# A change to a kernel

A Trainium2 kernel in raw Bass for eight cores. Each change is traced through the code before it is run; then its result is given, and at the end why.

## The inputs

From the reference program:

~~~python
kernel_name = 'mk_recurrent_d2_jaxref_r8_78a5b9'
~~~

The reference program's inputs, by name, type and shape, before any split over the cores:

~~~text
L0_attn_x: float32 [8, 512, 128]
L0_attn_in_proj_w: float32 [384, 128]
L0_attn_conv_w: float32 [256, 1, 4]
L0_attn_conv_b: float32 [256]
L0_attn_x_proj_w: float32 [128, 256]
L0_attn_dt_proj_w: float32 [256, 256]
L0_attn_dt_proj_b: float32 [256]
L0_attn_A_log: float32 [256, 64]
L0_attn_D: float32 [256]
L0_attn_out_proj_w: float32 [128, 256]
L0_ffn_in_proj_w: float32 [384, 128]
L0_ffn_in_proj_b: float32 [384]
L0_ffn_out_proj_w: float32 [128, 128]
L0_ffn_out_proj_b: float32 [128]
L0_ffn_ln1_g: float32 [128]
L0_ffn_ln1_b: float32 [128]
L0_ffn_ln2_g: float32 [128]
L0_ffn_ln2_b: float32 [128]
L0_ffn_w_group: float32 [128, 4]
L0_ffn_b_group: float32 [4]
L0_ffn_w_expert: float32 [4, 128, 2]
L0_ffn_b_expert: float32 [4, 2]
L0_ffn_w1: float32 [8, 128, 256]
L0_ffn_b1: float32 [8, 256]
L0_ffn_w2: float32 [8, 256, 128]
L0_ffn_b2: float32 [8, 128]
L1_attn_W_qkv: float32 [384, 128]
L1_attn_W_proj: float32 [128, 128]
L1_attn_b_proj: float32 [128]
L1_ffn_gate_w: float32 [15, 128]
L1_ffn_fc1_w: float32 [15, 256, 128]
L1_ffn_fc1_b: float32 [15, 256]
L1_ffn_geglu_mult: float32 [15, 128]
L1_ffn_fc2_w: float32 [15, 128, 128]
L1_ffn_fc2_b: float32 [15, 128]
L1_ffn_s_fc1_w: float32 [512, 128]
L1_ffn_s_fc1_b: float32 [512]
L1_ffn_s_geglu_mult: float32 [256]
L1_ffn_s_fc2_w: float32 [128, 256]
L1_ffn_s_fc2_b: float32 [128]
~~~

## The kernel

This version passes the check below. Parts that the changes do not touch are left out, as marked.

~~~python
from contextlib import ExitStack
from concourse import mybir
F32 = mybir.dt.float32
F32R = mybir.dt.float32r
ALU = mybir.AluOpType
ACT = mybir.ActivationFunctionType
AX = mybir.AxisListType.X
P = 128
CORES = 8
S = 512
T = S // P
H = 2
TH = T // H
SH = S // H
NH, HD = 16, 8
NG = NH // 4
DI = 256
E0, G0 = 8, 4
F0 = 256
E1, F1 = 15, 128
FS = 256
H1, HD1 = 4, 32
EPS = 1e-5
LN2 = 0.6931471805599453
SCALE = float(HD) ** -0.5
DECAY, GAIN = 0.9, 0.1
KS = 3 * HD
# ... lines 28 to 45 stand in the diff
           "gexp": 10, "expert": 11, "eexp": 12, "comb": 13, "cturn": 17, "cT": 18, "bias": 19}
POST_SLOTS = [1.5, 1.0]
POST0 = [ITEMS * (NG - 1) + OUTPUT + 3, ITEMS * (NI - 1) + OUTPUT + 3]
TAIL_AT = {"stats2": 0, "z2": 2, "gain": 3, "tanh": 4, "w": 5, "ws": 6, "stats3": 7, "xn1": 9, "turn4": 10, "xT1": 10,
           "logits1": 12, "lsub": 11, "lexp": 14}
GATE1_AT = {"lsum": 12, "score": 15, "top8": 17, "rep": 18, "mask": 18, "tsum": 19, "comb": 21, "cturn1": 23, "cT1": 23,
            "bias1": 27}
SPLIT1 = [ATT_END - 8 + 2 * i for i in range(1 + (E1 + 1) // 2)]
TAIL_SLOTS = [1.0, 1.5]
DOWN0 = 3
TAIL0 = [MOE0[0][-1] + 4, MOE0[1][-1] + 4]
GATE1 = [TAIL0[0] - 1, TAIL0[1] + 14]
RING, DOWN, ADD = 3, 5, 6
# ... lines 59 to 64 left out
class Uses:
    def __init__(self, made, read, names):
        self.made, self.read = made, read
        self.at = {n: i for i, n in enumerate(names)}
    def start(self, name):
        return self.at[name]
    def full(self, name):
        return self.at[name] + 1
class Steps:
    def __init__(self, sem, names):
        self.sem = sem
# ... lines 76 to 88 stand in the diff
        at.append((GATE1[h] + GATE1_AT["cturn1"], f"cT1_{h}"))
# ... lines 90 to 95 stand in the diff
V = {}
for _name, _width in VEC:
    V[_name] = sum(w for n, w in VEC[:len(V)])
NVEC = sum(w for _, w in VEC)
ROWS = ["ln1_g", "ln1_b", "ln2_g", "ln2_b", "gate_b", "bo", "bp", "sb"]
# ... lines 101 to 103 left out
TAIL = ["stats2", "moments2", "eps2", "rstd2", "z2", "gain", "bias", "tanh", "half", "w", "ws", "x_new",
        "stats3", "moments3", "eps3", "rstd3", "xn1"]
GATE1_STEPS = ["lmax", "lexp", "lsum", "lrec", "score", "top8", "top3", "rep", "mask", "tw", "tsum", "tsum_eps", "trec", "comb"]
FIN = ["gated", "w", "out"]
CONSTS = ["pad", "mhalf", "v_zero", "v_ones", "up", "bv_wide", "decay", "ebase", "lg", "m8v", "lv"]
SETUP = ["dt_half", "w_out0"]
def build(nc, d, out):
    with ExitStack() as ctx:
        def sb(name, shape, dt=F32):
            return ctx.enter_context(nc.sbuf_tensor(name, shape, dt))
        def sem(name):
            return ctx.enter_context(nc.semaphore(name))
        def flat(ap):
            return ap.rearrange("p a n -> p (a n)")
        w_k = sb("w_k", [P, NG, P])
        w_q = sb("w_q", [P, NG, P])
        w_v = sb("w_v", [P, P])
        w_in0 = sb("w_in0", [P, DI + P])
# ... lines 122 to 133 left out
        sfc2 = sb("sfc2", [P, 2, P])
# ... lines 135 to 148 left out
        xT = sb("xT", [P, S])
# ... lines 150 to 152 left out
        stack_a = sb("stack_a", [P, 2, S], F32R)
        qs = sb("qs", [P, NG, S], F32R)
        ks = sb("ks", [P, NG, S], F32R)
        qm = sb("qm", [P, 2, 4, SH], F32R)
        qx = sb("qx", [P, 2, 4, SH], F32R)
        v_aug = sb("v_aug", [P, T, NH, 32])
        nm = sb("nm", [P, 2, TH, 4])
        pad = sb("pad", [P, TH, P])
        probs = sb("probs", [P, 8, S])
# ... lines 162 to 165 left out
        up = sb("up", [P, 2, S + 3])
# ... lines 167 to 174 left out
        z1 = sb("z1", [P, TH, P])
# ... lines 176 to 211 left out
        bank = [ctx.enter_context(nc.psum_tensor(f"bank{i}", [P, S], F32)) for i in range(8)]
        ps_m, ps_t = bank[0:2], bank[2:4]
        ps_o, ps_a, ps_b, ps_c = bank[4:8]
        ps_g = bank[2:5]
        ps_y = bank[0:2]
# ... lines 217 to 220 left out
        w_in, w_val = sem("w_in"), sem("w_val")
# ... lines 222 to 224 left out
        w_lin1 = sem("w_lin1")
        w_ffn1 = sem("w_ffn1")
        ga = Uses(sem("ga_made"), sem("ga_read"), GA_USES)
        gb = Uses(sem("gb_made"), sem("gb_read"), GB_USES)
        gc = Uses(sem("gc_made"), sem("gc_read"), gc_uses())
# ... lines 230 to 239 stand in the diff
        s_made, s_read = sem("s_made"), sem("s_read")
        pieces = sem("pieces")
        t_made, exp_done = sem("t_made"), sem("exp_done")
        pv_done, ot_made = sem("pv_done"), sem("ot_made")
        rden_done = sem("rden_done")
# ... lines 245 to 249 left out
        z_made, z_sb, y_made, y_read = (sem(n) for n in ("z_made", "z_sb", "y_made", "y_read"))
# ... lines 251 to 255 left out
        scaled1 = sem("scaled1")
        out_sem = sem("out_sem")
        def col(name, i=0, n=P):
            return vec[0:n, V[name] + i:V[name] + i + 1]
        def wide(name, n):
            return vec[:, V[name]:V[name] + n]
# ... lines 262 to 286 left out
        def fc1_pair(i):
            return flat(fc1[:, 2 * i:min(2 * i + 2, E1), :])
        def fc1_pair_hi(i):
            t = (qs, ks)[i // NG]
            return t[:, i % NG, 0:2 * F1 * min(2, E1 - 2 * i)]
        def fc1_pair_lo(i):
            t = (qm, qx)[i // NG][:].rearrange("p a r n -> p (a r n)")
            lo = 4 * F1 * (i % NG)
            return t[:, lo:lo + 2 * F1 * min(2, E1 - 2 * i)]
        def unit_weights(u, i):
            if u < 2:
                lo = i * FS + u * P
                return stack_a[:, 0, lo:lo + P], stack_a[:, 1, lo:lo + P]
            e = u - 2
            lo = e % 2 * 2 * F1 + i * F1
            return fc1_pair_hi(e // 2)[:, lo:lo + F1], fc1_pair_lo(e // 2)[:, lo:lo + F1]
# ... lines 303 to 309 stand in the diff
        block = program.__enter__()
        @block.sync
        def _(sp):
            xr = d["x"].rearrange("b (t p) d -> b p t d", p=P)[0]
            sp.dma_start(half(x_all, 0), half(xr, 0)).then_inc(x_in[0], 16)
            sp.dma_start(w_k[:], d["w_k"]).then_inc(w_stack, 16)
            sp.dma_start(vec[:], d["vec"]).then_inc(w_vec, 16)
            sp.dma_start(w_in0[:], d["w_in0"]).then_inc(w_in, 16)
            sp.dma_start(w_v[:], d["w_v"]).then_inc(w_val, 16)
            for dst, name in ((w_o0, "w_o0"), (w_gate0, "w_gate0"), (b2, "b2"), (fb2, "fc2_b")):
                sp.dma_start(dst[:], d[name]).then_inc(w_early, 16)
            sp.dma_start(rows[:], d["rows"].partition_broadcast(P)).then_inc(w_early, 16)
            for dst, name in ((w_dt, "w_dt"), (w_out0, "w_out0")):
                sp.dma_start(dst[:], d[name]).then_inc(w_ssm, 16)
            for dst, name in ((w1, "w1"), (w2, "w2")):
                sp.dma_start(dst[:], d[name]).then_inc(w_moe0, 16)
            for dst, name in ((w_qkv1, "w_qkv1"), (w_proj1, "w_proj1"), (w_gate1, "w_gate1"), (block1, "block1")):
                sp.dma_start(dst[:], d[name]).then_inc(w_lin1, 16)
            for dst, name in ((sfc1, "sfc1"), (sfc2, "sfc2"), (fc1, "fc1"), (fc2, "fc2")):
                sp.dma_start(dst[:], d[name]).then_inc(w_ffn1, 16)
# ... lines 330 to 334 left out
        @block.tensor
        def _(pe):
            def turn(dst, src, n):
                for t in range(n):
                    mm = pe.transpose(dst[:, t * P:(t + 1) * P], src[:, t * P:(t + 1) * P], ident[:])
# ... lines 340 to 362 stand in the diff
                turn(ps_c, flat(pad), TH).then_inc(gc.made, 1)
            def scores(j):
                n, kt, rp = j // ITEMS, j % ITEMS // 2, j % 2
# ... lines 366 to 376 stand in the diff
                pe.wait_ge(exp_done, ITEMS * n + 2 * kt + 2)
                if n == 0 and kt == 0:
                    pe.wait_ge(v_read, 1)
                if n >= 1 and kt == 0:
                    pe.wait_ge(ot_made, n)
                for r in range(4):
                    mm = pe.matmul(ps_o[32 * r:32 * r + 32, 0:SH], v_aug[:, kt, 4 * g + r, :],
                                   probs[:, 2 * kt + r // 2, r % 2 * SH:(r % 2 + 1) * SH], start=(kt == 0), stop=(kt == T - 1))
                mm.then_inc(pv_done, 1)
            def ssm_at(s):
                for i in range(2):
                    if s == AT[f"z{i}"]:
# ... lines 389 to 394 stand in the diff
                        pe.matmul(ps_a[:], w_dt[:, 1, i * P:(i + 1) * P], uc[:, 1, :], start=False, stop=True).then_inc(ga.made, 1)
                if s == AT["p"]:
                    pe.wait_ge(ssm_gu, 2)
                    pe.wait_ge(setup.sem, setup.after("w_out0"))
                    pe.wait_ge(ga.read, ga.start("p"))
                    pe.matmul(ps_a[:], w_out0[:, 0, :], gu[:, 0, :], start=True, stop=False)
                if s == AT["p"] + SECOND:
                    pe.matmul(ps_a[:], w_out0[:, 1, :], gu[:, 1, :], start=False, stop=True).then_inc(ga.made, 1)
                if s == AT["res"]:
                    pe.wait_ge(ga.read, ga.start("res"))
                    pe.matmul(ps_a[:], w_in0[:, DI:DI + P], xT[:], start=True, stop=True).then_inc(ga.made, 1)
                if s == AT["s_turn"]:
                    pe.wait_ge(ga.read, ga.full("res"))
                    turn(ps_a, sT, T).then_inc(ga.made, 1)
            def post_at(h, p):
                c, ps = post[h], ps_b
# ... lines 411 to 416 stand in the diff
                    for t in range(TH):
                        mm = pe.matmul(ps[:, t * P:(t + 1) * P], o_nT[:, t * P:(t + 1) * P], w_o0[:], start=True, stop=True)
                    mm.then_inc(gb.made, 1)
                if p == POST_AT["turn2"]:
                    pe.wait_ge(c.sem, c.after("z"))
                    pe.wait_ge(gb.read, gb.start(f"turn2_{h}"))
                    turn(ps, flat(z1), TH).then_inc(gb.made, 1)
                if p == POST_AT["logits"]:
                    pe.wait_ge(gb.read, gb.start(f"logits_{h}"))
                    n = G0 + E0
                    for t in range(TH):
                        mm = pe.matmul(ps[:, n * t:n * (t + 1)], x1T[:, h, t * P:(t + 1) * P], w_gate0[:], start=True, stop=True)
                    mm.then_inc(gb.made, 1)
                if p == POST_AT["cturn"]:
                    pe.wait_ge(c.sem, c.after("second"))
                    pe.wait_ge(gb.read, gb.start(f"cturn_{h}"))
                    for t in range(TH):
                        mm = pe.transpose(ps[0:E0, t * P:(t + 1) * P], comb[:, h, t].rearrange("p g e -> p (g e)"), ident[:])
                    mm.then_inc(gb.made, 1)
                if p == POST_AT["bias"]:
                    pe.wait_ge(gb.read, gb.start(f"bias_{h}"))
                    for t in range(TH):
                        mm = pe.matmul(ps[:, t * P:(t + 1) * P], cT[:, h, t * P:(t + 1) * P], b2[:], start=True, stop=True)
                    mm.then_inc(gb.made, 1)
            def expert_up(h, e):
                k = h * E0 + e
                if e == 0:
# ... lines 444 to 455 stand in the diff
                mm.then_inc(z_made, 1)
            def expert_down(h, e):
                k = h * E0 + e
                pe.wait_ge(z_sb, 2 * (k + 1))
                if k == 0:
                    pe.wait_ge(s_read, ITEMS * NI)
                if k >= 2:
                    pe.wait_ge(y_read, k - 1)
                for t in range(TH):
                    for c in range(2):
                        mm = pe.matmul(ps_y[k % 2][:, t * P:(t + 1) * P], hz[:, k % 2, c, t * P:(t + 1) * P], w2[:, e, c, :],
                                       start=(c == 0), stop=(c == 1))
                mm.then_inc(y_made, 1)
# ... lines 469 to 473 left out
            def tail_at(h, p):
# ... lines 475 to 479 left out
                if p == TAIL_AT["logits1"]:
# ... lines 481 to 483 left out
                    for t in range(TH):
                        mm = pe.matmul(ps_a[:, E1 * t:E1 * (t + 1)], xT1[:, h, t * P:(t + 1) * P], w_gate1[:], start=True, stop=True)
                    mm.then_inc(ga.made, 1)
            def gate1_at(h, p):
                if p == GATE1_AT["cturn1"]:
                    pe.wait_ge(gate1[h].sem, gate1[h].after("comb"))
                    pe.wait_ge(gc.read, gc.start(f"cT1_{h}"))
                    for t in range(TH):
                        mm = pe.transpose(ps_c[0:E1, t * P:(t + 1) * P], comb1[:, TH * h + t, :], ident[:])
                    mm.then_inc(gc.made, 1)
                if p == GATE1_AT["bias1"]:
                    pe.wait_ge(gc.read, gc.start(f"bias1_{h}"))
                    for t in range(TH):
                        mm = pe.matmul(ps_c[:, t * P:(t + 1) * P], cT1[:, h, t * P:(t + 1) * P], fb2[:], start=True, stop=True)
                    mm.then_inc(gc.made, 1)
            def lin_at(h, p):
# ... lines 500 to 502 left out
                if p == LIN_AT["kv"]:
                    pe.wait_ge(gb.read, gb.start(f"lkv_{h}"))
                    for t in range(TH):
                        mm = pe.matmul(ps_b[:, 2 * P * t:2 * P * (t + 1)], xT1[:, h, t * P:(t + 1) * P], w_qkv1[:, P:3 * P],
                                       start=True, stop=True)
                    mm.then_inc(gb.made, 1)
            def lin_end_at(p):
                if p == LIN2_AT["vk"]:
                    pe.wait_ge(gb.read, gb.start("vk"))
                    pe.wait_ge(consts.sem, consts.after("lv"))
                    for t in range(T):
                        mm = pe.matmul(ps_b[:, 0:P + 1], lk[:, t, :], lv[:, t, 0:P + 1], start=(t == 0), stop=(t == T - 1))
                    mm.then_inc(gb.made, 1)
                for h in range(H):
                    if p == LIN2_AT["num"] + 2 * h:
                        pe.wait_ge(gb.read, gb.start(f"num_{h}"))
                        for t in range(TH):
                            n = P + H1
                            tt = TH * h + t
                            mm = pe.matmul(ps_b[:, n * t:n * (t + 1)], lqT[:, tt * P:(tt + 1) * P], kvx[:], start=True, stop=True)
# ... lines 523 to 527 left out
                    if p == LIN2_AT["pr"] + 2 * h:
                        pe.wait_ge(gc.read, gc.full(f"loT_{h}"))
                        pe.wait_ge(gb.read, gb.start(f"pr_{h}"))
                        for t in range(TH):
                            tt = TH * h + t
                            mm = pe.matmul(ps_b[:, t * P:(t + 1) * P], l_oT[:, tt * P:(tt + 1) * P], w_proj1[:], start=True, stop=True)
                        mm.then_inc(gb.made, 1)
            def unit_up(h, u):
# ... lines 536 to 550 left out
                for i, at in ((1, 0), (0, SH)):
# ... lines 552 to 555 left out
                    mm = pe.matmul(o, lo, xh, start=False, stop=True)
                mm.then_inc(gx_made, 1)
            def unit_down(h, u):
# ... lines 559 to 565 left out
                for t in range(TH):
                    mm = pe.matmul(ps_y[k % 2][:, t * P:(t + 1) * P], a1[:, k % RING, t * P:(t + 1) * P], w, start=True, stop=True)
                mm.then_inc(y1_made, 1)
# ... lines 569 to 573 left out
            pe.wait_ge(consts.sem, consts.after("pad"))
            for i in range(WARM[0]):
                warm()
            pe.wait_ge(w_ident, 16)
            for h in range(H):
                pe.wait_ge(pre[h].sem, pre[h].after("xn"))
                pe.wait_ge(ga.read, ga.start(f"xT_{h}"))
                turn(ps_a, flat(half(xn, h)), TH).then_inc(ga.made, 1)
                for i in range(WARM[h + 1]):
# ... lines 583 to 597 stand in the diff
                if s < ITEMS * NI:
                    maxima(s)
                for n in range(NI):
                    for kt in range(T):
                        if s == ITEMS * n + WEIGHTED[kt]:
                            weighted(n, kt)
# ... lines 604 to 615 stand in the diff
                        shift(n)
                    if s == ITEMS * n + OUTPUT + 1:
                        pe.wait_ge(ot_made, n + 1)
                        pe.wait_ge(gc.read, gc.start(f"ot{n}"))
                        turn(ps_c, oT[:], TH).then_inc(gc.made, 1)
# ... lines 621 to 627 left out
                lin_end_at(s - LIN_END)
                ffn1(s)
        @block.scalar
        def _(act):
            a = nc.scalar
# ... lines 633 to 649 stand in the diff
                        act.wait_ge(ga.made, ga.full(f"z{i}"))
                        if i == 0:
# ... lines 652 to 663 stand in the diff
                        a.activation(tap[:, k % 2, :], up[:, i, j:j + S], ACT.Identity,
                                     scale=col("conv_w", 4 * i + j)).then_inc(conv_tap, 1)
                if s == AT["s_turn"] + 1:
                    act.wait_ge(ga.made, ga.full("s_turn"))
                    a.copy(flat(s_tok), ps_a[:]).then_inc(ga.read, 1)
            def post_at(h, p):
                c = post[h]
                if p == POST_AT["on_sb"]:
                    act.wait_ge(gb.made, gb.full(f"onT_{h}"))
                    a.copy(o_nT[:], ps_b[:, 0:SH]).then_inc(gb.read, 1)
                if p == POST_AT["x1"]:
                    act.wait_ge(gb.made, gb.full(f"turn2_{h}"))
                    a.activation(x1T[:, h, :], ps_b[:, 0:SH], ACT.Identity, bias=col("ln1_b"), scale=col("ln1_g")).then_inc(gb.read, 1)
# ... lines 677 to 685 left out
            def expert(h, e):
# ... lines 687 to 690 left out
                for c in range(2):
                    a.activation(hz[:, k % 2, c, :], ps_z(k)[:, SH * c:SH * (c + 1)], ACT.Relu,
                                 bias=col("b1", 2 * e + c)).then_inc(z_sb, 1)
# ... lines 694 to 696 left out
                    act.wait_ge(c.sem, c.after("bias"))
# ... lines 698 to 721 left out
            def unit(h, u):
# ... lines 723 to 726 left out
                bias = col("sfc1_b", 2 + u) if u < 2 else col("fc1_b", 2 * expert_of(u) + 1)
                a.activation(gel[:, k % RING, :], ps_g[k % RING][:, 0:SH], ACT.Gelu, bias=bias).then_inc(gelu_done, 1)
            def fin_at(h, p):
                if p == FIN_AT["tanh"]:
                    act.wait_ge(y1_read, UNITS * (h + 1))
                    if h == 1:
                        act.wait_ge(fin[0].sem, fin[0].after("w"))
                    a.activation(fth[:], half(acc1, h), ACT.Tanh, scale=0.5).then_inc(fin_th, 1)
            for h in range(H):
# ... lines 736 to 760 stand in the diff
                        act.wait_ge(pv_done, T * (n + 1))
                        if n >= 1:
                            act.wait_ge(gc.made, gc.full(f"ot{n - 1}"))
                        a.copy(oT[:], ps_o[:, 0:SH]).then_inc(ot_made, 1)
                for h in range(H):
                    post_at(h, post_step(h, s))
                if s == SPLIT1[0]:
                    act.wait_ge(ga.read, ga.full("k3"))
                    act.wait_ge(gb.read, gb.full("q3"))
                    act.wait_ge(w_ffn1, 16 * 4)
                    a.copy(stack_a[:, 0, :], sfc1[:]).then_inc(fc1_hi, 1)
                if s in SPLIT1[1:]:
                    i = SPLIT1.index(s) - 1
                    act.wait_ge(t_made, ITEMS * NI)
# ... lines 775 to 787 left out
        def _(dve):
            v = nc.vector
            def stats(src, i, lo, n, chain, names):
                for t in range(n):
                    ins = v.bn_stats(st6[:, i, lo + t], src[:, t])
                ins.then_inc(chain.sem, 1)
                dve.wait_ge(chain.sem, chain.after(names[0]))
                for t in range(n):
                    ins = v.bn_aggr(mv[:, i, lo + t], st6[:, i, lo + t])
                ins.then_inc(chain.sem, 1)
            def normal(dst, src, i, lo, n):
                for t in range(n):
# ... lines 800 to 813 stand in the diff
                dve.wait_ge(s_made, ITEMS * (n + 1))
                q = qs[:, g, SH * h:SH * (h + 1)]
                v.tensor_tensor(q, q.bitcast(F32), ps_c[:, 0:SH], ALU.add).then_inc(gc.read, 1)
            def ssm_at(s):
                for i in range(2):
                    if s == AT[f"z{i}"] + SECOND + 2:
                        dve.wait_ge(ga.read, ga.full(f"z{i}"))
                        dve.wait_ge(conv_add, 6)
                        v.scalar_tensor_tensor(out=gu[:, i, :], in0=th[:, i, :], scalar=3.0, in1=uc[:, i, :], op0=ALU.add,
                                               op1=ALU.mult).then_inc(ssm_gu, 1)
                if s == AT["p"] + SECOND + 1:
                    dve.wait_ge(ga.made, ga.full("p"))
                    dve.wait_ge(consts.sem, consts.after("decay"))
                    v.tensor_tensor_scan(scan[:], decay[:], ps_a[:], 0.0, ALU.mult, ALU.add).then_inc(ga.read, 1)
# ... lines 828 to 830 left out
            def outputs(n):
# ... lines 832 to 836 left out
                dst = half(o_n, h)[:, :, 32 * g:32 * (g + 1)].rearrange("p t (r d) -> p t r d", r=4)
# ... lines 838 to 892 left out
            def add_expert(h, e):
# ... lines 894 to 902 left out
                for t in range(TH):
                    sums = acc0[:, TH * h + t]
                    ins = v.scalar_tensor_tensor(out=sums, in0=ps_y[k % 2][:, t * P:(t + 1) * P],
# ... lines 906 to 949 left out
            def gate1_at(h, p):
# ... lines 951 to 966 left out
                if p == GATE1_AT["top8"]:
                    dve.wait_ge(c.sem, c.after("score"))
                    for t in range(TH):
                        ins = v.max(m8[:, t], lg[:, 2, t])
                    step("top8", ins)
                    v.tensor_copy(m8v[:, :, 0:3], m8[:, :, 0:3]).then_inc(c.sem, 1)
                if p == GATE1_AT["rep"]:
                    dve.wait_ge(c.sem, c.after("top3"))
                    for t in range(TH):
                        ins = v.match_replace(lg[:, 3, t], m8v[:, t], lg[:, 2, t], -2.0)
# ... lines 977 to 979 left out
                    step("mask", v.tensor_tensor(ex(4), ex(3), ex(2), ALU.not_equal))
# ... lines 981 to 1014 left out
            def unit(h, u):
# ... lines 1016 to 1020 left out
                bias = col("sfc1_b", u) if u < 2 else col("fc1_b", 2 * expert_of(u))
                v.scalar_tensor_tensor(out=a1[:, k % RING, :], in0=ps_g[k % RING][:, SH:S], scalar=bias, in1=gel[:, k % RING, :],
                                       op0=ALU.add, op1=ALU.mult).then_inc(a1_done, 1)
            def add_unit(h, u):
# ... lines 1025 to 1035 left out
                for t in range(TH):
                    sums = acc1[:, TH * h + t]
                    ins = v.scalar_tensor_tensor(out=sums, in0=ps_y[k % 2][:, t * P:(t + 1) * P],
# ... lines 1039 to 1041 left out
            def fin_at(h, p):
                c = fin[h]
                if p == FIN_AT["tanh"]:
                    dve.wait_ge(gb.read, gb.full(f"pr_{h}"))
                    dve.wait_ge(y1_read, UNITS * (h + 1))
                    v.tensor_tensor(fv[:], half(acc1, h), half(s1, h), ALU.mult).then_inc(c.sem, 1)
                if p == FIN_AT["gate"]:
                    dve.wait_ge(c.sem, c.after("gated"))
                    dve.wait_ge(fin_th, h + 1)
                    v.scalar_tensor_tensor(out=fw[:], in0=fth[:], scalar=1.0, in1=fv[:], op0=ALU.add, op1=ALU.mult).then_inc(c.sem, 1)
                    dve.wait_ge(c.sem, c.after("w"))
                    v.scalar_tensor_tensor(out=half(x_all, h), in0=fw[:], scalar=0.5, in1=half(x_all, h), op0=ALU.mult,
                                           op1=ALU.add).then_inc(c.sem, 1)
            for h in range(H):
                dve.wait_ge(x_in[h], 16)
                stats(half(x_all, h), 0, TH * h, TH, pre[h], ["stats"])
            for h in range(H):
# ... lines 1059 to 1074 stand in the diff
                    if s == ITEMS * n + OUTPUT + 2:
                        outputs(n)
                if s == AT["bo"] + 1:
                    dve.wait_ge(gc.made, gc.full("bo"))
                    v.tensor_tensor(bo_all[:], rows[:, ROWS.index("bo"), :], ps_c[:, 0:P], ALU.add).then_inc(gc.read, 1)
                if s == AT["tables"]:
                    dve.wait_ge(w_ssm, 16 * 2)
                    dve.wait_ge(w_early, 16 * 5)
                    v.tensor_scalar(vec[:, V["dt_half"]:V["dt_half"] + 2], vec[:, V["dt_b"]:V["dt_b"] + 2], -LN2, 0.5, ALU.add,
                                    ALU.mult).then_inc(setup.sem, 1)
                    v.tensor_scalar(w_out0[:], w_out0[:], 0.25 * GAIN, None, ALU.mult).then_inc(setup.sem, 1)
# ... lines 1086 to 1110 left out
        def _(pool):
            p = nc.gpsimd
            def rsqrt(i, lo, n, chain, names):
                pool.wait_ge(chain.sem, chain.after(names[0]))
                p.tensor_scalar(rstd[:, i, 0, lo:lo + n], mv[:, i, lo:lo + n, 1], EPS, None, ALU.add).then_inc(chain.sem, 1)
                pool.wait_ge(chain.sem, chain.after(names[1]))
                p.tensor_tensor(rstd[:, i, 1, lo:lo + n], rstd[:, i, 0, lo:lo + n], mhalf[:, 0:n], ALU.pow).then_inc(chain.sem, 1)
            p.memset(pad[:], 0.0).then_inc(consts.sem, 1)
            p.memset(mhalf[:], -0.5).then_inc(consts.sem, 1)
            p.memset(v_aug[:], 0.0).then_inc(consts.sem, 1)
            pool.wait_ge(consts.sem, consts.after("v_zero"))
            p.memset(v_aug[:, :, :, HD:HD + 1], 1.0).then_inc(consts.sem, 1)
            p.memset(up[:, :, 0:3], 0.0).then_inc(consts.sem, 1)
            pool.wait_ge(consts.sem, consts.after("mhalf"))
            for h in range(H):
                rsqrt(0, TH * h, TH, pre[h], ["moments", "eps"])
            pool.wait_ge(w_vec, 16)
            p.tensor_copy(bv_wide[:], col("bv").broadcast_to([P, P])).then_inc(consts.sem, 1)
# ... lines 1129 to 1135 stand in the diff
                p.tensor_tensor(qm[:, n % 2], q, wide("strip1", H1).unsqueeze(2).broadcast_to([P, 4, SH]),
                                ALU.mult).then_inc(qm_made, 1)
            def shift_pieces(n):
                pool.wait_ge(s_read, ITEMS * (n + 1))
                if n >= 1:
                    pool.wait_ge(gc.made, gc.full(f"shift{n - 1}"))
                else:
                    pool.wait_ge(consts.sem, consts.after("pad"))
                at = strips(pad[:])
                p.tensor_copy(at[:, :, :, KS].bitcast(F32R), nm[:, n % 2]).then_inc(pieces, 1)
                pool.wait_ge(pieces, 2 * n + 1)
                p.tensor_tensor(at[:, :, :, KS + 1], nm[:, n % 2], at[:, :, :, KS], ALU.subtract).then_inc(pieces, 1)
            def shifted(n):
                h, g = n // NG, n % NG
                pool.wait_ge(gc.read, gc.full(f"shift{n}"))
                if n >= 2:
                    pool.wait_ge(t_made, ITEMS * (n - 1))
                q = qs[:, g, SH * h:SH * (h + 1)].bitcast(F32).unsqueeze(1).broadcast_to([P, 2, SH])
                for rp in range(2):
                    one = vec[:, V["strip1"] + 2 * rp:V["strip1"] + 2 * rp + 2]
                    p.tensor_tensor(qx[:, n % 2, 2 * rp:2 * rp + 2, :], q, one.unsqueeze(2).broadcast_to([P, 2, SH]),
                                    ALU.mult).then_inc(qx_made, 1)
            def scale_down(lo, hi):
                p.tensor_tensor(fc2[:, lo:hi], fc2[:, lo:hi], vec[:, V["mult"] + lo:V["mult"] + hi].unsqueeze(2).broadcast_to([P, hi - lo, P]),
                                ALU.mult).then_inc(scaled1, 1)
            def conv_sum(k):
                i = k // 3
                pool.wait_ge(conv_first, 2)
                pool.wait_ge(conv_tap, k + 1)
                if k:
# ... lines 1166 to 1186 stand in the diff
            p.tensor_tensor(xnb[:], xn[:], bo_all[:].unsqueeze(1).broadcast_to([P, T, P]), ALU.add).then_inc(xnb_made, 1)
            p.memset(decay[:], DECAY).then_inc(consts.sem, 1)
            p.memset(ebase[:], 2.718281828459045).then_inc(consts.sem, 1)
# ... lines 1190 to 1208 stand in the diff
                pool.wait_ge(acc0_init, 2 * h + 1)
                p.tensor_tensor(half(acc0, h), half(acc0, h), row("ln1_b", TH), ALU.add).then_inc(acc0_init, 1)
            shift_pieces(6)
            rsqrt(1, 0, TH, post[0], ["moments1", "eps1"])
            shifted(6)
# ... lines 1214 to 1219 stand in the diff
            for h in range(H):
                rsqrt(2, TH * h, TH, tail[h], ["moments2", "eps2"])
                rsqrt(3, TH * h, TH, tail[h], ["moments3", "eps3"])
            pool.wait_ge(ga.read, ga.full("logits1_1"))
            p.tensor_tensor(lg[:, 1, :, 0:E1], ebase[:], lg[:, 0, :, 0:E1], ALU.pow).then_inc(gate1[1].sem, 1)
# ... lines 1225 to 1243 left out
        "bq": strips(bi[0:P], range(3)).T, "bk": strips(bi[P:2 * P], range(3), 2).T,
        "mbq": strips(bi[0:P], [lo_q]).T, "mbk": strips(bi[P:2 * P], [lo_k]).T,
# ... lines 1246 to 1274 left out
        "w_q": c(strips(wi[0:P], range(3)).transpose(2, 0, 1)),
        "w_k": c(strips(wi[P:2 * P], range(3)).transpose(2, 0, 1)),
# ... lines 1277 to 1309 left out
~~~

## The check

Each version is built for the chip and then run in the instruction-level simulator with its race detector on. The run must end, and the outputs must be finite and agree with the reference within bounds. A version can fail by a data race, a semaphore race, a deadlock, NaN or inf, wrong values, a read of memory that it has not written, or a refusal by the build. The simulator fills memory that was never written with NaN and refuses most reads of bytes that still belong to an earlier tile.

## Change 1, to the kernel above

~~~diff
--- before.py
+++ after.py
@@ -28,18 +28,17 @@
 NI = H * NG
 ITEMS = 8
 LAG = 16
-EARLY = 4
-WARM = [8, 1, 1]
+WARM = [6, 0, 1]
 ATT_END = ITEMS * NI + LAG + 6
-MOE0 = [[ATT_END + o for o in (-14, -12, -10, -5, -2, 0, 3, 6)],
+MOE0 = [[ATT_END + o for o in (-5, -3, -1, 1, 3, 5, 7, 9)],
         [ATT_END + o for o in (11, 13, 16, 17, 19, 20, 22, 25)]]
 UNITS = E1 + 2
 FFN1 = [MOE0[1][-1] + 2, MOE0[1][-1] + 2 + 2 * UNITS]
 END = FFN1[1] + 2 * UNITS + 16
-AT = {"k1": 0, "q1": 1, "bo": 3, "k2": 5, "q2": 7, "k3": 11, "q3": 15, "conv": 7, "tables": 22, "z0": 29, "z1": 36, "p": 44,
-      "res": 52, "s_turn": 58}
-TAP = 3
-SECOND = 4
+AT = {"k2": 3, "q2": 4, "v": 7, "u0": 9, "u1": 10, "conv": 11, "k3": 13, "q3": 15, "bo": 16, "tables": 22,
+      "z0": 65, "z1": 68, "p": 72, "res": 75, "s_turn": 77}
+TAPS = [12, 18, 26, 34, 42, 50]
+SECOND = 1
 SHIFT, OUTPUT = 10, LAG + 10
 WEIGHTED = [LAG + 5, LAG + 5, LAG + 9, LAG + 9]
 POST_AT = {"onT": 0, "on_sb": 1, "proj": 2, "r1": 2, "rstd1": 4, "z": 5, "turn2": 6, "x1": 7, "logits": 8, "group": 9,
@@ -76,13 +75,13 @@
         self.at = {n: i for i, n in enumerate(names)}
     def after(self, name):
         return self.at[name] + 1
-GA_USES = ["xT_0", "xT_1", "k0", "k1", "k2", "k3", "z0", "z1", "p", "res", "s_turn",
+GA_USES = ["xT_0", "xT_1", "k0", "k2", "u0", "k3", "z0", "z1", "p", "res", "s_turn",
            "turn4_0", "logits1_0", "turn4_1", "logits1_1"]
-GB_USES = ["q0", "q1", "q2", "q3",
+GB_USES = ["q0", "q2", "u1", "q3",
            "onT_0", "proj_0", "turn2_0", "logits_0", "cturn_0", "bias_0", "onT_1", "proj_1", "turn2_1", "logits_1", "cturn_1",
            "bias_1", "lq_0", "lkv_0", "lq_1", "lkv_1", "vk", "num_0", "num_1", "pr_0", "pr_1"]
 def gc_uses():
-    at = [(0, "bo")]
+    at = [(-1, "k1"), (AT["bo"], "bo")]
     for n in range(NI):
         at += [(ITEMS * n + SHIFT, f"shift{n}"), (ITEMS * n + OUTPUT + 1, f"ot{n}")]
     for h in range(H):
@@ -90,6 +89,16 @@
         at.append((LIN_END + LIN2_AT["oT"] + 2 * h, f"loT_{h}"))
         at.append((GATE1[h] + GATE1_AT["bias1"], f"bias1_{h}"))
     return [n for _, n in sorted(at)]
+def max_bank(i):
+    if i < 4:
+        return i % 2
+    if i < 12:
+        return (2, 3, 0, 1)[i % 4]
+    return i % 2 if i < 16 else (0, 1, 5)[(i - 16) % 3]
+def score_bank(j):
+    return (2, 3, 6)[j % 3] if 6 <= j < 36 else (2, 3)[j % 2]
+def last_on(bank_of, b, end):
+    return max((i for i in range(end) if bank_of(i) == b), default=None)
 VEC = [("bq", NG), ("bk", NG), ("mbq", NG), ("mbk", NG), ("mq", 1), ("mk", 1), ("conv_w", 8), ("conv_b", 2), ("dt_b", 2),
        ("dt_half", 2), ("bv", 1), ("ln1_g", 1), ("ln1_b", 1), ("b1", 16), ("fc1_b", 30), ("mult", 15), ("sfc1_b", 4),
        ("s_mult", 2), ("strip1", H1)]
@@ -230,10 +239,10 @@
         consts = Steps(sem("consts"), CONSTS)
         setup = Steps(sem("setup"), SETUP)
         pre = [Steps(sem(f"pre{h}"), PRE) for h in range(H)]
-        u_made, u_read = sem("u_made"), sem("u_read")
         v_made, v_read = sem("v_made"), sem("v_read")
         conv_first, conv_tap, conv_add = sem("conv_first"), sem("conv_tap"), sem("conv_add")
         ssm_gu = sem("ssm_gu")
+        go = Uses(sem("go_made"), sem("go_read"), ["q1"])
         stack_hi = sem("stack_hi")
         xnb_made = sem("xnb_made")
         qm_made, qx_made = sem("qm_made"), sem("qx_made")
@@ -303,7 +312,12 @@
         def before_bias(h):
             return sum(MOE0[h][e] + DOWN0 < POST0[h] + int((POST_AT["bias"] + 1) * POST_SLOTS[h]) for e in range(E0))
         def ps_z(k):
-            return ps_a if k < EARLY else ps_t[k % 2]
+            return ps_t[k % 2]
+        def stack_at(k):
+            g = k // 2
+            if k % 2 == 0:
+                return (gc, "k1", ps_c) if g == 1 else (ga, f"k{g}", ps_a)
+            return (go, "q1", ps_o) if g == 1 else (gb, f"q{g}", ps_b)
         def expert_of(u):
             return u - 2
         program = nc.Block()
@@ -340,23 +354,28 @@
                 return mm
             def warm():
                 pe.matmul(ps_c[:, 0:SH], pad[:, 0, :], flat(pad), start=True, stop=True)
-            def stack(ps, uses, name, w, g):
+            def stack(k):
+                uses, name, ps = stack_at(k)
                 pe.wait_ge(uses.read, uses.start(name))
-                pe.matmul(ps[:], w[:, g, :], xT[:], start=True, stop=True).then_inc(uses.made, 1)
+                pe.matmul(ps[:], (w_k, w_q)[k % 2][:, k // 2, :], xT[:], start=True, stop=True).then_inc(uses.made, 1)
             def maxima(i):
                 n, t, r = i // ITEMS, i % ITEMS // 4, i % 4
                 h, g = n // NG, n % NG
                 if i % ITEMS == 0 and h == 0:
-                    pe.wait_ge(ga.read, ga.full(f"k{g}"))
-                    pe.wait_ge(gb.read, gb.full(f"q{g}"))
-                if i >= 2:
-                    pe.wait_ge(s_read, i - 1)
+                    for k in (2 * g, 2 * g + 1):
+                        uses, name, _ = stack_at(k)
+                        pe.wait_ge(uses.read, uses.full(name))
+                was = last_on(max_bank, max_bank(i), i)
+                if was is not None:
+                    pe.wait_ge(s_read, was + 1)
+                elif max_bank(i) == 5:
+                    pe.wait_ge(ga.read, ga.full("k3"))
                 if n == 0:
                     q, k = qs[32 * r:32 * r + KS, g, t * P:(t + 1) * P], ks[32 * r:32 * r + KS, g, :]
                 else:
                     pe.wait_ge(qm_made, n)
                     q, k = qm[:, n % 2, r, t * P:(t + 1) * P], ks[:, g, :]
-                pe.matmul(ps_m[i % 2][:], q, k, start=True, stop=True).then_inc(s_made, 1)
+                pe.matmul(bank[max_bank(i)][:], q, k, start=True, stop=True).then_inc(s_made, 1)
             def shift(n):
                 pe.wait_ge(pieces, 2 * n + 2)
                 pe.wait_ge(gc.read, gc.start(f"shift{n}"))
@@ -366,11 +385,15 @@
                 g = n % NG
                 if j % ITEMS < 2:
                     pe.wait_ge(qx_made, 2 * n + rp + 1)
-                if j == 0:
-                    pe.wait_ge(u_read, 2)
-                if j >= 2:
-                    pe.wait_ge(exp_done, j - 1)
-                pe.matmul(ps_t[j % 2][:], ks[:, g, kt * P:(kt + 1) * P], qx[:, n % 2, 2 * rp:2 * rp + 2, :],
+                b = score_bank(j)
+                was = last_on(score_bank, b, j)
+                if was is not None:
+                    pe.wait_ge(exp_done, was + 1)
+                elif b == 6:
+                    pe.wait_ge(gb.read, gb.full("q3"))
+                else:
+                    pe.wait_ge(s_read, last_on(max_bank, b, ITEMS * NI) + 1)
+                pe.matmul(bank[b][:], ks[:, g, kt * P:(kt + 1) * P], qx[:, n % 2, 2 * rp:2 * rp + 2, :],
                           start=True, stop=True).then_inc(t_made, 1)
             def weighted(n, kt):
                 g = n % NG
@@ -389,6 +412,7 @@
                         if i == 0:
                             pe.wait_ge(conv_add, 6)
                             pe.wait_ge(w_ssm, 16 * 2)
+                            pe.wait_ge(s_read, ITEMS * NI)
                         pe.wait_ge(ga.read, ga.start(f"z{i}"))
                         pe.matmul(ps_a[:], w_dt[:, 0, i * P:(i + 1) * P], uc[:, 0, :], start=True, stop=False)
                     if s == AT[f"z{i}"] + SECOND:
@@ -411,6 +435,8 @@
                 if p == POST_AT["onT"]:
                     pe.wait_ge(gc.read, gc.full(f"ot{NG * h + NG - 1}"))
                     pe.wait_ge(gb.read, gb.start(f"onT_{h}"))
+                    if h == 0:
+                        pe.wait_ge(exp_done, last_on(score_bank, 6, ITEMS * NI) + 1)
                     turn(ps, flat(half(o_n, h)), TH).then_inc(gb.made, 1)
                 if p == POST_AT["proj"]:
                     pe.wait_ge(gb.read, gb.start(f"proj_{h}"))
@@ -444,12 +470,8 @@
                     pe.wait_ge(gb.read, gb.full(f"turn2_{h}"))
                 if k == 0:
                     pe.wait_ge(w_moe0, 16 * 2)
-                    pe.wait_ge(ga.read, ga.full("s_turn"))
-                if k == EARLY:
                     pe.wait_ge(exp_done, ITEMS * NI)
-                if 1 <= k < EARLY:
-                    pe.wait_ge(z_sb, 2 * k)
-                if k >= EARLY + 2:
+                if k >= 2:
                     pe.wait_ge(z_sb, 2 * (k - 1))
                 for c in range(2):
                     mm = pe.matmul(ps_z(k)[:, SH * c:SH * (c + 1)], w1[:, e, c * P:(c + 1) * P], x1T[:, h, :], start=True, stop=True)
@@ -583,15 +605,8 @@
                     warm()
             pe.wait_ge(w_stack, 16 * 2)
             pe.wait_ge(ga.read, ga.full("xT_1"))
-            stack(ps_a, ga, "k0", w_k, 0)
-            stack(ps_b, gb, "q0", w_q, 0)
-            pe.wait_ge(w_in, 16)
-            for i in range(2):
-                pe.matmul(ps_t[i][:], w_in0[:, i * P:(i + 1) * P], xT[:], start=True, stop=True).then_inc(u_made, 1)
-            pe.wait_ge(w_val, 16)
-            for t in range(T):
-                mm = pe.matmul(ps_o[:, t * P:(t + 1) * P], xT[:, t * P:(t + 1) * P], w_v[:], start=True, stop=True)
-            mm.then_inc(v_made, 1)
+            for k in range(4):
+                stack(k)
             for s in range(END):
                 if 0 <= s - LAG < ITEMS * NI:
                     scores(s - LAG)
@@ -604,12 +619,23 @@
                 if s == AT["bo"]:
                     pe.wait_ge(w_early, 16 * 5)
                     pe.wait_ge(consts.sem, consts.after("bv_wide"))
+                    pe.wait_ge(gc.read, gc.start("bo"))
                     pe.matmul(ps_c[:, 0:P], bv_wide[:], w_o0[:], start=True, stop=True).then_inc(gc.made, 1)
-                for g in range(1, NG):
-                    if s == AT[f"k{g}"]:
-                        stack(ps_a, ga, f"k{g}", w_k, g)
-                    if s == AT[f"q{g}"]:
-                        stack(ps_b, gb, f"q{g}", w_q, g)
+                for k in range(4, 2 * NG):
+                    at = AT["kq"[k % 2] + str(k // 2)]
+                    if s == at:
+                        stack(k)
+                for i, (uses, ps) in enumerate(((ga, ps_a), (gb, ps_b))):
+                    if s == AT[f"u{i}"]:
+                        pe.wait_ge(w_in, 16)
+                        pe.wait_ge(uses.read, uses.start(f"u{i}"))
+                        pe.matmul(ps[:], w_in0[:, i * P:(i + 1) * P], xT[:], start=True, stop=True).then_inc(uses.made, 1)
+                if s == AT["v"]:
+                    pe.wait_ge(w_val, 16)
+                    pe.wait_ge(go.read, go.full("q1"))
+                    for t in range(T):
+                        mm = pe.matmul(ps_o[:, t * P:(t + 1) * P], xT[:, t * P:(t + 1) * P], w_v[:], start=True, stop=True)
+                    mm.then_inc(v_made, 1)
                 ssm_at(s)
                 for n in range(NI):
                     if s == ITEMS * n + SHIFT:
@@ -633,17 +659,20 @@
             act.dma_start(half(x_all, 1), half(d["x"].rearrange("b (t p) d -> b p t d", p=P)[0], 1)).then_inc(x_in[1], 16)
             act.dma_start(ident[:], d["ident"]).then_inc(w_ident, 16)
             act.dma_start(w_q[:], d["w_q"]).then_inc(w_stack, 16)
-            def stack(uses, name, ps, k, mask, bias):
+            def stack(k):
+                uses, name, ps = stack_at(k)
                 act.wait_ge(uses.made, uses.full(name))
                 if k >= 2:
-                    act.wait_ge(*((ga.read, ga.full(f"k{k // 2 - 1}")) if k % 2 == 0 else (gb.read, gb.full(f"q{k // 2 - 1}"))))
-                a.activation(stack_a[:, k % 2, :], ps[:], ACT.Identity, bias=bias, scale=mask).then_inc(stack_hi, 1)
+                    was, name, _ = stack_at(k - 2)
+                    act.wait_ge(was.read, was.full(name))
+                mask, bias = (("mk", "mbk"), ("mq", "mbq"))[k % 2]
+                a.activation(stack_a[:, k % 2, :], ps[:], ACT.Identity, bias=col(bias, k // 2), scale=col(mask)).then_inc(stack_hi, 1)
             def exps(j):
                 n = j // ITEMS
                 act.wait_ge(t_made, j + 1)
                 if n >= 1:
                     act.wait_ge(pv_done, T * (n - 1) + j % ITEMS // 2 + 1)
-                a.activation(probs[:, j % ITEMS, :], ps_t[j % 2][:], ACT.Exp, scale=SCALE).then_inc(exp_done, 1)
+                a.activation(probs[:, j % ITEMS, :], bank[score_bank(j)][:], ACT.Exp, scale=SCALE).then_inc(exp_done, 1)
             def ssm_at(s):
                 for i in range(2):
                     if s == AT[f"z{i}"] + SECOND + 1:
@@ -652,12 +681,13 @@
                             act.wait_ge(setup.sem, setup.after("dt_half"))
                         a.activation(th[:, i, :], ps_a[:], ACT.Tanh, bias=col("dt_half", i), scale=0.5).then_inc(ga.read, 1)
                 if s == AT["conv"]:
-                    act.wait_ge(u_read, 2)
+                    act.wait_ge(ga.read, ga.full("u0"))
+                    act.wait_ge(gb.read, gb.full("u1"))
                     for i in range(2):
                         a.activation(uc[:, i, :], up[:, i, 0:S], ACT.Identity, bias=col("conv_b", i),
                                      scale=col("conv_w", 4 * i)).then_inc(conv_first, 1)
                 for k in range(6):
-                    if s == AT["conv"] + 2 + TAP * k:
+                    if s == TAPS[k]:
                         i, j = k // 3, k % 3 + 1
                         if k >= 2:
                             act.wait_ge(conv_add, k - 1)
@@ -736,25 +766,27 @@
                 act.wait_ge(ga.made, ga.full(f"xT_{h}"))
                 a.copy(xT[:, SH * h:SH * (h + 1)], ps_a[:, 0:SH]).then_inc(ga.read, 1)
             act.wait_ge(w_vec, 16)
-            stack(ga, "k0", ps_a, 0, col("mk"), col("mbk", 0))
-            stack(gb, "q0", ps_b, 1, col("mq"), col("mbq", 0))
-            act.wait_ge(consts.sem, consts.after("up"))
-            for i in range(2):
-                act.wait_ge(u_made, i + 1)
-                a.copy(up[:, i, 3:3 + S], ps_t[i][:]).then_inc(u_read, 1)
-            act.wait_ge(v_made, 1)
-            act.wait_ge(consts.sem, consts.after("v_ones"))
-            for t in range(T):
-                ins = a.copy(v_aug[:, t, :, 0:HD], ps_o[:, t * P:(t + 1) * P].rearrange("p (h d) -> p h d", d=HD))
-            ins.then_inc(v_read, 1)
+            for k in range(4):
+                stack(k)
             for s in range(END):
                 if 0 <= s - LAG < ITEMS * NI:
                     exps(s - LAG)
-                for g in range(1, NG):
-                    if s == AT[f"k{g}"] + 1:
-                        stack(ga, f"k{g}", ps_a, 2 * g, col("mk"), col("mbk", g))
-                    if s == AT[f"q{g}"] + 1:
-                        stack(gb, f"q{g}", ps_b, 2 * g + 1, col("mq"), col("mbq", g))
+                for k in range(4, 2 * NG):
+                    at = AT["kq"[k % 2] + str(k // 2)]
+                    if s == at + 1:
+                        stack(k)
+                for i, (uses, ps) in enumerate(((ga, ps_a), (gb, ps_b))):
+                    if s == AT[f"u{i}"] + 1:
+                        if i == 0:
+                            act.wait_ge(consts.sem, consts.after("up"))
+                        act.wait_ge(uses.made, uses.full(f"u{i}"))
+                        a.copy(up[:, i, 3:3 + S], ps[:]).then_inc(uses.read, 1)
+                if s == AT["v"] + 1:
+                    act.wait_ge(v_made, 1)
+                    act.wait_ge(consts.sem, consts.after("v_ones"))
+                    for t in range(T):
+                        ins = a.copy(v_aug[:, t, :, 0:HD], ps_o[:, t * P:(t + 1) * P].rearrange("p (h d) -> p h d", d=HD))
+                    ins.then_inc(v_read, 1)
                 ssm_at(s)
                 for n in range(NI):
                     if s == ITEMS * n + OUTPUT:
@@ -800,14 +832,16 @@
                     ins = v.tensor_scalar(dst[:, t], src[:, t], mv[:, i, lo + t, 0:1], rstd[:, i, 1, lo + t:lo + t + 1],
                                           ALU.subtract, ALU.mult)
                 return ins
-            def stack(uses, name, ps, k, dst, g, bias):
+            def stack(k):
+                uses, name, ps = stack_at(k)
+                g = k // 2
                 dve.wait_ge(stack_hi, k + 1)
-                v.scalar_tensor_tensor(out=dst[:, g, :], in0=ps[:], scalar=bias, in1=stack_a[:, k % 2, :].bitcast(F32),
-                                       op0=ALU.add, op1=ALU.subtract).then_inc(uses.read, 1)
+                v.scalar_tensor_tensor(out=(ks, qs)[k % 2][:, g, :], in0=ps[:], scalar=col(("bk", "bq")[k % 2], g),
+                                       in1=stack_a[:, k % 2, :].bitcast(F32), op0=ALU.add, op1=ALU.subtract).then_inc(uses.read, 1)
             def maximum(i):
                 n, t, r = i // ITEMS, i % ITEMS // 4, i % 4
                 dve.wait_ge(s_made, i + 1)
-                v.tensor_reduce(nm[:, n % 2, t, r:r + 1], ps_m[i % 2][:], AX, ALU.max, negate=True).then_inc(s_read, 1)
+                v.tensor_reduce(nm[:, n % 2, t, r:r + 1], bank[max_bank(i)][:], AX, ALU.max, negate=True).then_inc(s_read, 1)
             def shift_rows(n):
                 h, g = n // NG, n % NG
                 dve.wait_ge(gc.made, gc.full(f"shift{n}"))
@@ -1059,16 +1093,16 @@
                 dve.wait_ge(pre[h].sem, pre[h].after("rstd"))
                 normal(half(xn, h), half(x_all, h), 0, TH * h, TH).then_inc(pre[h].sem, 1)
             dve.wait_ge(w_vec, 16)
-            stack(ga, "k0", ps_a, 0, ks, 0, col("bk", 0))
-            stack(gb, "q0", ps_b, 1, qs, 0, col("bq", 0))
+            for k in range(2):
+                stack(k)
             for s in range(END):
                 if s < ITEMS * NI:
                     maximum(s)
-                for g in range(1, NG):
-                    if s == AT[f"k{g}"] + 2:
-                        stack(ga, f"k{g}", ps_a, 2 * g, ks, g, col("bk", g))
-                    if s == AT[f"q{g}"] + 2:
-                        stack(gb, f"q{g}", ps_b, 2 * g + 1, qs, g, col("bq", g))
+                if s < 2:
+                    stack(2 + s)
+                for k in range(4, 2 * NG):
+                    if s == AT["kq"[k % 2] + str(k // 2)] + 2:
+                        stack(k)
                 for n in range(NI):
                     if s == ITEMS * n + SHIFT:
                         shift_rows(n)
@@ -1129,7 +1163,8 @@
             def heads(n):
                 h, g = n // NG, n % NG
                 if n < NG:
-                    pool.wait_ge(gb.read, gb.full(f"q{g}"))
+                    uses, name, _ = stack_at(2 * g + 1)
+                    pool.wait_ge(uses.read, uses.full(name))
                 if n >= 2:
                     pool.wait_ge(s_made, ITEMS * (n - 1))
                 q = qs[:, g, SH * h:SH * (h + 1)].bitcast(F32).unsqueeze(1).broadcast_to([P, 4, SH])
@@ -1166,21 +1201,11 @@
                     pool.wait_ge(conv_add, k)
                 p.tensor_tensor(uc[:, i, :], uc[:, i, :], tap[:, k % 2, :], ALU.add).then_inc(conv_add, 1)
             heads(1)
-            shift_pieces(0)
-            conv_sum(0)
-            heads(2)
-            shifted(0)
-            conv_sum(1)
-            conv_sum(2)
-            shift_pieces(1)
-            heads(3)
-            shifted(1)
-            conv_sum(3)
-            conv_sum(4)
-            shift_pieces(2)
-            conv_sum(5)
-            heads(4)
-            shifted(2)
+            for n in range(4):
+                shift_pieces(n)
+                heads(n + 2)
+                shifted(n)
+                conv_sum(n)
             pool.wait_ge(gc.read, gc.full("bo"))
             for h in range(H):
                 pool.wait_ge(pre[h].sem, pre[h].after("xn"))
@@ -1190,19 +1215,11 @@
             p.memset(lg[:], -1.0).then_inc(consts.sem, 1)
             p.memset(m8v[:], -1.0).then_inc(consts.sem, 1)
             p.memset(lv[:, :, P:P + 4], 1.0).then_inc(consts.sem, 1)
-            shift_pieces(3)
-            heads(5)
-            shifted(3)
-            pool.wait_ge(w_ffn1, 16 * 4)
-            scale_down(0, E1 // 2)
-            shift_pieces(4)
-            heads(6)
-            shifted(4)
-            scale_down(E1 // 2, E1)
-            shift_pieces(5)
-            heads(7)
-            shifted(5)
-            p.tensor_tensor(sfc2[:], sfc2[:], wide("s_mult", 2).unsqueeze(2).broadcast_to([P, 2, P]), ALU.mult).then_inc(scaled1, 1)
+            for n in range(4, 6):
+                shift_pieces(n)
+                heads(n + 2)
+                shifted(n)
+                conv_sum(n)
             def residual(h):
                 pool.wait_ge(post[h].sem, post[h].after("z"))
                 p.tensor_tensor(half(acc0, h), z1[:], row("ln1_g", TH), ALU.mult).then_inc(acc0_init, 1)
@@ -1214,6 +1231,10 @@
             residual(0)
             shift_pieces(7)
             shifted(7)
+            pool.wait_ge(w_ffn1, 16 * 4)
+            scale_down(0, E1 // 2)
+            scale_down(E1 // 2, E1)
+            p.tensor_tensor(sfc2[:], sfc2[:], wide("s_mult", 2).unsqueeze(2).broadcast_to([P, 2, P]), ALU.mult).then_inc(scaled1, 1)
             rsqrt(1, TH, TH, post[1], ["moments1", "eps1"])
             residual(1)
             pool.wait_ge(consts.sem, consts.after("m8v"))
~~~

### Trace

Step 1. Hunks in order.
- Constants: `EARLY` and `TAP` go. `WARM`, `MOE0[0]`, `AT` and `SECOND` change, and `TAPS` is new.
- Use lists: ga has `k0,k2,u0,k3`, gb has `q0,q2,u1,q3`, gc gains `k1`. New helpers are `max_bank`, `score_bank` and `last_on`.
- Semaphores: `u_made`/`u_read` go and `go` arrives.
- `ps_z` is always bank 2 or 3, and `stack_at` is new.
- PE: stack, maxima, scores, z0, onT and expert_up waits change; u and v move into the loop.
- ACT: stack, exps, taps, u and v copies change.
- DVE: stack and maximum change.
- Pool: heads wait, conv order and scale_down position change.

Step 2. Stack banks. k=0..3 go to banks 5 (ga k0), 6 (gb q0), 7 (gc k1), 4 (go q1). PE waits are ga.read 2, gb.read 0, gc.read 0 and go.read 0. Warm matmuls also write bank 7, but they precede on PE, whose matmuls complete in program order. ACT `stack(2)` waits on `stack(0)`'s read before reusing `stack_a[:, 0]`, and `stack(3)` on `stack(1)`'s. DVE waits `stack_hi, k + 1`, so ACT and DVE never read one bank together. Could DVE block? It does stacks 0 and 1, `maximum(0)`, stack 2, `maximum(1)`, stack 3. `maxima(0)` needs only k0 and q0, so there is no cycle.

Step 3. Later stacks.
- k2: PE s=3 (ga.read 3), ACT s=4, DVE s=5.
- q2: 4, 5, 6.
- u0: PE s=9 waits ga.read 4 (k2 read), ACT s=10. u1: PE s=10 waits gb.read 2, ACT s=11.
- k3: PE s=13 waits ga.read 5; q3: s=15 waits gb.read 3.

Each list order matches its issue order. `maxima(16)` needs k2/q2 (DVE s=5, 6). `maxima(24)` needs q3, read at DVE s=17. These counts agree.

Step 4. gc order. The sort gives k1 (-1), shift0 (10), bo (16), shift1 (18), shift2 (26), ot0 (27). PE issues in that order, and bo now has `gc.read, gc.start("bo")` = 2, satisfied by DVE's k1 and shift0 reads. DVE takes bo at s=17. Pool's `gc.full("bo")` is 3, so it cannot be met early.

Step 5. Maxima banks. i=0..3 give 0,1,0,1; 4..11 give 2,3,0,1 twice; 12..15 give 0,1,0,1; then 0,1,5. At i=12, bank 0 was last used by 10, so the wait is s_read 11. At i=16 the last is 14, wait 15. At i=18 bank 5 is new, and `pe.wait_ge(ga.read, ga.full("k3"))` covers both readers of k3. Row tiles differ at n=0 (r=0..3), and the Trainium skill's PSUM page warns that two row tiles in one bank collide. Consecutive writes to one bank have a DVE read between them, so they cannot overlap. After i=63, bank 5 passes to z0, which waits s_read 64.

Step 6. Score banks. j=0 takes bank 2, whose last maximum is 8, so wait s_read 9; j=1 takes bank 3, wait 10. j=6 takes bank 2 after 4, j=7 bank 3 after 5, j=8 bank 6 on `gb.full("q3")`. j=35 is bank 6's last; j=36 takes bank 2 after 33, wait exp_done 34; j=37 takes bank 3 after 34. ACT reads `bank[score_bank(j)]`, the same function. `onT_0` goes to bank 6 at s=53 and waits exp_done 36. scores(35) issued at s=51, so that wait is reachable.

Step 7. v and q1 on bank 4. v at s=7 waits go.read 1, DVE s=1. ACT copies at s=8 after `v_ones`. `weighted(0, 0)` at s=21 waits `v_read`, hence bank 4 is handed on cleanly.

Step 8. Convolution. ACT copies both u, then at s=11 waits `ga.full("u0")`=5 and `gb.full("u1")`=3; both copies precede it in that queue. The pad columns are covered by the `consts.after("up")` wait. Tap k overwrites slot k%2, guarded by conv_add k-1, which is conv_sum(k-2). z0 waits conv_add 6, and the two Pool loops issue conv_sum 0..3 and 4..5, six in all.

Step 9. Does Pool's new interleave deadlock? conv_sum(n) now precedes heads(n+3) and shifted(n+1).
- heads(3), for maxima at s=24, follows conv_sum(0), tap at s=12, and shift_pieces(1) at s_read 16.
- heads(3) also needs q3, which ACT reaches after exps(0). That needs shifted(0), earlier in Pool's queue.
- scores(16) at s=32 needs shifted(2), after conv_sum(1) with its tap at s=18.
- heads(5), for s=40, follows conv_sum(2), tap s=26, which needs conv_add 1, already done.
- scores(32) at s=48 needs shifted(4), after conv_sum(3), tap s=34. heads(7), for s=56, follows conv_sum(4), tap s=42.
- scores(48) at s=64 needs shifted(6), after conv_sum(5), tap s=50.

Every need points to an earlier step, so no cycle appears.

Step 10. Moved scaling. scale_down and the sfc2 multiply come after shifted(7) and keep the `w_ffn1` wait. They still increment scaled1 three times. FFN1 starts at s=113. The consumers' lines are left out; their target counts need not change.

Step 11. Gated path. z0 runs 65/66, ACT 67, DVE 68; z1 68/69, ACT 70, DVE 71. p runs 72/73, after ssm_gu 2, with the scan at 74; res 75, s_turn 77, ACT copy 78. Accumulations in bank 5 are uninterrupted, since maxima end at 63. The reader of res is among lines left out; its step is not visible.

Step 12. Experts. MOE0[0] is 81..95 by 2, then 97. ATT_END is 86, so k=0 issues after scores(63) at s=79, and `exp_done, ITEMS * NI` frees banks 2 and 3. k=2 waits z_sb 2, k=3 waits 4. The dropped ga `s_turn` wait guarded bank 5, which experts no longer touch. Could readers of s_tok have leaned on it? Those lines are left out. `before_bias(0)` goes from 3 to 0 (84 is not below 83); its use is left out too.

Step 13. Tail shift. TAIL0[0] becomes 99 and GATE1[0] 98; turn4_0 falls at 109 and TAIL0[1] stays 115, so the ga order holds. bias_1 in gb falls about 104, before xT1 exists for lq_0.

Step 14. Weighing. No printed line yields a race, a cycle or unwritten data. The riskiest new access is bank 6 shared by scores and `onT_0`, closed by the `exp_done, last_on(score_bank, 6, ITEMS * NI) + 1` wait. Remaining doubt lies in the unseen users of before_bias, res and s_tok. The forecast is a pass.

Verdict before the run: it passes the check (chance of passing: 75 in 100).

### Result

The version passed the check. It also gave the right result on a Trainium2 chip.

## Why change 1 passed

A near version deadlocked:

~~~text
DeadlockException: Deadlock detected!
simulate(): machine quiescent with 14 timeline(s) still parked — deadlock:
  Core 0: PE waits for ACT, ACT waits for PE.
  Core 0: PE is stuck at I-165 (EventSemaphore, just before kernel.py:378): ga_read (Sem113) is 5 and must be >= 6. ACT I-1610 (Activation, kernel.py:682) would add 1, but comes 117 instructions after I-1428, where ACT is stuck; 9 more instructions would add to it.
  Core 0: ACT is stuck at I-1428 (Activation, kernel.py:675): t_made (Sem137) is 0 and must be >= 1. PE I-174 (Matmult, kernel.py:396) would add 1, but comes 6 instru
~~~

From that version to this one:

~~~diff
--- before.py
+++ after.py
@@ -95,5 +95,5 @@
     if i < 12:
         return (2, 3, 0, 1)[i % 4]
-    return (0, 1, 5)[i % 3]
+    return i % 2 if i < 16 else (0, 1, 5)[(i - 16) % 3]
 def score_bank(j):
     return (2, 3, 6)[j % 3] if 6 <= j < 36 else (2, 3)[j % 2]
~~~

The easiest break is bank 5. The maxima borrow it while `k3` still has to pass through it, and PE holds `pe.wait_ge(ga.read, ga.full("k3"))`, which is a count of 6. The printed code decides this case.

DVE supplies the sixth count through `stack(6)` at s=15, after `maximum(s)` in the same trip. DVE therefore reaches it only once `maximum(14)` and `maximum(15)` have seen `s_made` 15 and 16.

The near version's `(0, 1, 5)[i % 3]` gives bank 5 to i=14. PE then waits for `k3`'s read before issuing the matmul that `maximum(14)` needs, and DVE cannot get to s=15. The message shows `ga_read` at 5, needing 6. ACT is stuck on `t_made` >= 1, which fits `exps(0)` at s=16, because `scores(0)` lies behind PE's wait. The message prints PE and ACT and offers ACT I-1610 as an incrementer among others. It does not name DVE's `k3` read, but the five uses listed before `k3` in `GA_USES` account for the count of 5, so that read is still due and is one of the "9 more".

Here `i % 2 if i < 16 else (0, 1, 5)[(i - 16) % 3]` keeps i=14 on bank 0, and bank 5 first falls to i=18. By then DVE's read at s=15 needs only maxima up to 15, which PE has already issued.

The trace in hindsight. The forecast was right, but the decisive point was only half closed. Step 5 found i=18 as the first use of bank 5 and quoted the `k3` wait, closing it as protection of the bank's readers. It did not ask whether DVE could reach that read, at s=15 behind `maximum(14)`, before PE blocked. Step 9 looked for cycles through Pool's order, and Step 14 ranked bank 6 above bank 5.

The 97 in Step 12 is the first entry of `MOE0[1]`; `MOE0[0]` ends at 95.

Steps 10, 11 and 12 noted left-out lines: consumers of `scaled1`, the reader of `res`, readers of `s_tok`, and use of `before_bias`. Step 13 rested on left-out step mapping without saying so. The pass shows no fault there in the run made.

To carry over. When a rotation over PSUM banks gains a bank that another use still occupies, check that the engine freeing it reaches that read without first needing the work the new wait holds back: here DVE's `k3` read at s=15 against the first maximum placed on bank 5.
